# A change to a kernel

A Trainium2 kernel in raw Bass. Each change is traced through the code before it is run; then its result is given, and at the end why.

## The inputs

From the reference program:

~~~python
kernel_name = 'mk_prb_d1_jaxref_r4_a5697a'
_drawn_inputs = setup_inputs
def setup_inputs(seed: int=0):
    np.random.seed(seed)
    _w = jnp.asarray
    def _L0_attn_setup():
        import jax, jax.numpy as jnp
        import numpy as np
        DIM = 256
        B, N = (8, 1024)
        EPS = 1e-06
        key = jax.random.key(seed)
        k1, k2, k3, k4 = jax.random.split(key, 4)
        x = jax.random.normal(k1, (B, N, DIM), dtype=jnp.float32)
        s = 1.0 / np.sqrt(DIM)
        W_qkv = jax.random.uniform(k2, (3 * DIM, DIM), jnp.float32, -s, s)
        W_out = jax.random.uniform(k3, (DIM, DIM), jnp.float32, -s, s)
        b_out = jax.random.uniform(k4, (DIM,), jnp.float32, -s, s)
        return {'x': x, 'W_qkv': W_qkv, 'W_out': W_out, 'b_out': b_out}
    _L0_attn_in = _L0_attn_setup()
    def _L0_ffn_setup():
        import jax, jax.numpy as jnp
        import numpy as np
        B, T, C = (2, 128, 256)
        I = 1024
        E = 8
        K = 2
        key = jax.random.key(seed)
        ks = jax.random.split(key, 8)
        s = 0.02
        return {'x': jax.random.normal(ks[0], (B, T, C), jnp.float32), 'Wr1': jax.random.normal(ks[1], (C, C // 4), jnp.float32) * s, 'br1': jnp.zeros((C // 4,), jnp.float32), 'Wr2': jax.random.normal(ks[2], (C // 4, E), jnp.float32) * s, 'br2': jnp.zeros((E,), jnp.float32), 'Ws1': jax.random.normal(ks[3], (C, I), jnp.float32) * s, 'bs1': jnp.zeros((I,), jnp.float32), 'Ws2': jax.random.normal(ks[4], (I, C), jnp.float32) * s, 'bs2': jnp.zeros((C,), jnp.float32), 'We1': jax.random.normal(ks[5], (E, C, I), jnp.float32) * s, 'be1': jnp.zeros((E, I), jnp.float32), 'We2': jax.random.normal(ks[6], (E, I, C), jnp.float32) * s, 'be2': jnp.zeros((E, C), jnp.float32)}
    _L0_ffn_in = _L0_ffn_setup()
    _d = {'L0_attn_x': _L0_attn_in['x'], 'L0_attn_W_qkv': _L0_attn_in['W_qkv'], 'L0_attn_W_out': _L0_attn_in['W_out'], 'L0_attn_b_out': _L0_attn_in['b_out'], 'L0_ffn_Wr1': _L0_ffn_in['Wr1'], 'L0_ffn_br1': _L0_ffn_in['br1'], 'L0_ffn_Wr2': _L0_ffn_in['Wr2'], 'L0_ffn_br2': _L0_ffn_in['br2'], 'L0_ffn_Ws1': _L0_ffn_in['Ws1'], 'L0_ffn_bs1': _L0_ffn_in['bs1'], 'L0_ffn_Ws2': _L0_ffn_in['Ws2'], 'L0_ffn_bs2': _L0_ffn_in['bs2'], 'L0_ffn_We1': _L0_ffn_in['We1'], 'L0_ffn_be1': _L0_ffn_in['be1'], 'L0_ffn_We2': _L0_ffn_in['We2'], 'L0_ffn_be2': _L0_ffn_in['be2']}
    _x0 = _d['L0_attn_x']
    _d['L0_attn_x'] = jax.random.normal(jax.random.fold_in(jax.random.key(seed), 1), (8, 512, 256), dtype=_x0.dtype)
    del _x0
    return _d
def setup_inputs(seed=0):
    import zlib
    import numpy as np
    out = dict(_drawn_inputs(seed))
    spreads = {'L0_ffn_br1': (0.0, 0.1),
     'L0_ffn_br2': (0.0, 0.1),
     'L0_ffn_bs1': (0.0, 0.1),
     'L0_ffn_bs2': (0.0, 0.1),
     'L0_ffn_be1': (0.0, 0.35),
     'L0_ffn_be2': (0.0, 0.1)}
    factors = {'L0_attn_W_qkv': 3.697, 'L0_attn_W_out': 3.624}
    for name, (base, spread) in spreads.items():
        noise = np.random.default_rng([zlib.crc32(name.encode()), seed]).standard_normal(out[name].shape)
        drawn = base * np.exp(spread * noise) if base else spread * noise
        out[name] = jnp.asarray(drawn.astype(out[name].dtype))
    for name, factor in factors.items():
        out[name] = (out[name] * factor).astype(out[name].dtype)
    return out
~~~

## The kernel

This version passes the check below. Parts that the changes do not touch are left out, as marked.

~~~python
import concourse.bass as bass
from concourse import mybir
from contextlib import ExitStack
P = 128
ROWS, C, I, E = 4096, 256, 1024, 8
NB, SEQ = 8, 512
TB = SEQ // P
NG = ROWS // P
HID = C // 4
TILE = 256
NT = (2 * ROWS + E * (TILE - 1)) // TILE
NS = ROWS // TILE
N1 = NS // 2
N2 = N1 + NT
NALL = NT + NS
COLS = NT * 2
# ... lines 17 to 24 left out
def build_program(nc, x, wts, wa, wr, br1, wr2, br2, b1, b2, bo, out):
    f32, f16, i32 = mybir.dt.float32, mybir.dt.float16, mybir.dt.int32
    ALU, ACT, AX = mybir.AluOpType, mybir.ActivationFunctionType, mybir.AxisListType
# ... lines 28 to 40 left out
    with ctx:
        def sem(name):
            return ctx.enter_context(nc.semaphore(name))
        def sem2(name):
            return [sem(name + "_even"), sem(name + "_odd")]
        def sb(stack, name, shape, dt):
            return stack.enter_context(nc.sbuf_tensor(name, shape, dt))
# ... lines 48 to 50 left out
        xt = sb(ctx, "tile_rows_T", [P, 2, 4, TILE], f16)
        list_i = sb(ctx, "list_rows", [P, COLS], i32)
# ... lines 53 to 75 left out
        half = sb(pa, "half", [P, 1], f16)
# ... lines 77 to 80 left out
        sd = sb(pa, "std", [P, 2, TB], f32)
# ... lines 82 to 87 left out
        b2b = sb(ctx, "b2_rows", [P, E + 1, C], f32)
        yg = sb(ctx, "expert_rows", [P, 2, 4, C], f32)
        ysb = sb(ctx, "y_rows", [P, 2, 2 * C], f32)
        base_o = yg[:, 1, :, :].rearrange("p (q h) c -> p q (h c)", q=2)
# ... lines 92 to 95 left out
        def carve(shape, dt, parts=P):
            n = 1
            for d in shape:
                n *= d
            words = n * (1 if dt == f16 else 2)
            ap = scratch[0:parts, at[0]:at[0] + words]
            at[0] += words + words % 2
            if dt != f16:
                ap = ap.bitcast(dt)
            if len(shape) == 2:
                ap = ap.rearrange("p (a b) -> p a b", b=shape[1])
            elif len(shape) == 3:
                ap = ap.rearrange("p (a b c) -> p a b c", b=shape[1], c=shape[2])
            return ap
        Wa = carve([2, 2, CHUNK], f16)
        xs = carve([2, TB * C], f32)
        xo = carve([2, TB * C], f32)
        L = carve([NG, E], f32)
        tm = carve([NT * E], f32)
        tb = carve([NG, E], f32)
        M1, M2 = carve([NG, E], f32), carve([NG, E], f32)
        cx = carve([NG + 1, E], f16)
        iota_e, iota_m = carve([NG, E], f32), carve([E, 16], f32)
        br2s = carve([E], f32)
        assert at[0] <= 8 * 2 * CHUNK
        at[0] = 8 * 2 * CHUNK
        oh = carve([4 * TB, P + COLS], f16)
# ... lines 123 to 129 stand in the diff
        posf, pint = carve([NG, 2], f32), carve([3, NG * 2], i32)
        before, ones = carve([P], f16), carve([P], f16)
        ranks = carve([NG + 1, E], f32)
        assert at[0] <= (NCH - SCR) * 2 * CHUNK
        ta = tm[:, 0:NG * E].rearrange("p (g e) -> p g e", e=E)
        cmp_m = tm[:, 0:E * 16].rearrange("p (e m) -> p e m", m=16)
        cmp_j = tm[0:1, 0:NT * E].rearrange("p (j e) -> p j e", e=E)
        bank = [ctx.enter_context(nc.psum_tensor(f"bank{i}", [P, 512], f32)) for i in range(8)]
        Q_B = (0, 1)
        KV_B = (2, 3)
# ... lines 140 to 145 stand in the diff
            return bank[i][:, :].bitcast(f16)
        consts_up, small_in, b2_in, bsum_done = sem("consts_up"), sem("small_in"), sem("b2_in"), sem("bsum_done")
        w_in, wo_in, w_hi, w_lo = sem2("weight_loaded"), sem2("opening_weight_loaded"), sem("weight_hi_done"), sem("weight_lo_done")
        wr_hi, wr_lo = sem("router_weight_hi"), sem("router_weight_lo")
        x_in, xo_in, rows_st, base_st = sem2("x_loaded"), sem2("x_again_loaded"), sem2("rows_stored"), sem2("base_stored")
        stats_d, aggr_d, var_d, sd_d = sem("bn_stats_done"), sem("mean_var_step"), sem("var_done"), sem("std_done")
        nw_d, xn_d, xhi_d, xlo_d = sem("newton_step"), sem("normed_done"), sem("normed_hi_done"), sem("normed_lo_done")
        tr_d, xth_d, xtl_d = sem("transposed"), sem("xT_hi_done"), sem("xT_lo_done")
        hid_d, r_d, lg_ps, lg_d = sem("router_hidden_done"), sem("router_relu_done"), sem("logits_product"), sem("logits_done")
        q_ps, qr_d, q_hi, q_lo = sem("q_product"), sem("q_relu_done"), sem("q_hi_done"), sem("q_lo_done")
        kv_ps, kr_d, kv_hi, kv_lo = sem("kv_product"), sem("k_relu_done"), sem("kv_hi_done"), sem("kv_lo_done")
        kt_ps, kt_hi, kt_lo = sem("kvT_product"), sem("kvT_hi_done"), sem("kvT_lo_done")
        ko_ps, ko_hi, ko_lo = sem("kvo_product"), sem("kvo_hi_done"), sem("kvo_lo_done")
# ... lines 159 to 165 stand in the diff
        y_ps, y_ev, y_st = sem("down_product"), sem("down_evacuated"), sem2("y_stored")
        bs_in, bs_d = sem2("base_rows_in"), sem("base_added")
        idy_d, yg_in, cb, cb_d = sem2("gather_places_done"), sem2("expert_rows_in"), sem("combine_step"), sem("combined")
        lt_in, lt, lt_d, lt_st = sem2("late_base_in"), sem("late_step"), sem("late_combined"), sem2("late_stored")
# ... lines 170 to 173 left out
        def _(sp):
# ... lines 175 to 180 left out
            for dst, src in ((Wrf[:, :, :], wr), (wr2s[:, :], wr2), (br1s[:, :], br1), (b1s[:, :], b1),
                             (br2s, br2.to_broadcast([P, E]))):
# ... lines 183 to 217 left out
            sp.dma_start(b2b[:, :, :].rearrange("p e c -> p (e c)"),
                         b2.to_broadcast([P, (E + 1) * C])).then_inc(b2_in, 16)
            sp.dma_start(bob, bo.to_broadcast([P, C])).then_inc(b2_in, 16)
            def chunks(J):
                for i in range(2):
                    sp.wait_ge(w_lo, J * 2 + (CH_OPEN + 1 + i))
                    sp.dma_start(stage[:, i, :], wts[ds(J * 2 + (CH_OPEN + i), 1)].rearrange("a p n -> (a p) n")).then_inc(wo_in[i], 16)
            def opening(g, q, ahead, chunks_ahead=True):
                J = g * 2 + q
                sp.wait_ge(bs_d, J + 1)
                sp.wait_ge(base_st[0], NB // 2 * 16)
                sp.wait_ge(base_st[1], NB // 2 * 16)
                sp.dma_start(base_o[:, q, :], shared(base_s, g, q)).then_inc(bs_in[q], 16)
                if ahead:
                    sp.wait_ge(tr3_d, J + 3)
                    sp.dma_start(xg[:, q, :, :].rearrange("p h n -> p (h n)"), shared(rows_s, g + 1, q)).then_inc(xo_rows[q], 16)
                if chunks_ahead:
                    chunks(J + 1)
                sp.wait_ge(bs_d, J + 3)
                sp.dma_start(shared(base_s, g, q), ysb[:, q, :]).then_inc(y_st[q], 16)
# ... lines 238 to 272 left out
            with sp.Fori(0, N1 // 2 - 1) as g:
# ... lines 274 to 282 left out
        def _(pool):
            for q in range(2):
                pool.dma_start(stage[:, q, :], wa[q]).then_inc(w_in[q], 16)
            for q in range(2):
                pool.sem_inc(rows_st[q], 16)
                pool.sem_inc(y_st[q], 16)
# ... lines 289 to 295 stand in the diff
            pool.memset(ident[:, :], 0.0)
            pool.memset(before, 1.0)
# ... lines 298 to 305 stand in the diff
            pool.affine_select(out=before, in_=before, compare_op=ALU.is_gt, fill=0.0,
                               base=0, pattern=[[1, P]], channel_multiplier=-1)
            def count(dst, pattern, base=0, by_partition=0):
                return pool.iota(dst, pattern=pattern, base=base, channel_multiplier=by_partition,
                                 allow_small_or_imprecise_dtypes=True)
            count(iota_e, [[0, NG], [1, E]])
            count(iota_m, [[0, E], [TILE, 16]])
            count(iota_j, [[1, NT], [0, E]])
            count(iota_p, [[1, P]])
            count(iota_c, [[1, COLS]])
            count(tok, [[SEQ, NB], [1, TB]], base=-(ROWS // 2), by_partition=TB).then_inc(consts_up, 1)
            with pool.Fori(0, CH_OPEN // 2) as g:
# ... lines 318 to 321 left out
            pool.wait_ge(list_d, 1)
            def gather(g, q):
                j = g * 2 + q
                pool.wait_ge(tr3_d, j + (N1 + 1))
                pool.tensor_copy(idxc[:, q, :], list_i[:, ds(j * 2, 2)]).then_inc(idx_d, 1)
# ... lines 327 to 368 left out
        def _(act):
            A = nc.scalar.activation
            def split_hi(q, turn, dst, loaded=w_in):
                act.wait_ge(loaded[q], turn * 16 + 16)
                A(dst, stage[:, q, :], ACT.Copy, scale=S_W).then_inc(w_hi, 1)
            def std(b, q):
                act.wait_ge(var_d, b + 1)
                A(sd[:, q, :], ve[:, q, :], ACT.Sqrt).then_inc(sd_d, 1)
            def x_hi(b, q, turn):
                act.wait_ge(xn_d, b + 1)
                act.wait_ge(rows_st[q], turn * 16 + 16)
                A(xhl[:, q, :, 0, :], xn[:, :, :], ACT.Copy).then_inc(xhi_d, 1)
            def xT_hi(b, q):
                act.wait_ge(tr_d, b * 2 + 1)
                A(xT[:, q, 0, :, :].rearrange("p c n -> p (c n)"), bank16(KV_B[0]), ACT.Copy).then_inc(xth_d, 1)
            def router(b):
                act.wait_ge(hid_d, b + 1)
                A(rr[:, :], bank[N_B][0:HID, :], ACT.Relu, bias=br1s[:, 0:1], scale=1.0 / (S_X * S_W)).then_inc(r_d, 1)
            def xT_lo(b, q):
                act.wait_ge(tr_d, b * 2 + 2)
                A(xT[:, q, 1, :, :].rearrange("p c n -> p (c n)"), bank16(KV_B[1]), ACT.Copy).then_inc(xtl_d, 1)
            def q_part(b, h):
                act.wait_ge(q_ps, b * 2 + h + 1)
                A(qr[:, h, :], bank[Q_B[h]][:, :], ACT.Relu, scale=SC).then_inc(qr_d, 1)
                act.wait_ge(qr_d, b * 2 + h + 1)
                A(qs[:, 0, h, :], qr[:, h, :], ACT.Copy, bias=EPS * S_Q).then_inc(q_hi, 1)
            def kv_part(b, t):
                act.wait_ge(kv_ps, b * 4 + t + 1)
                A(kr[:, t % 2, :], bank[KV_B[t % 2]][:, 0:C], ACT.Relu, scale=SC).then_inc(kr_d, 1)
                A(vs[:, 0, t, :], bank[KV_B[t % 2]][:, C:2 * C], ACT.Copy, scale=SC)
                act.wait_ge(kr_d, b * 4 + t + 1)
                A(ks[:, 0, t, :], kr[:, t % 2, :], ACT.Copy, bias=EPS * S_Q).then_inc(kv_hi, 1)
            def kvT_hi(b):
                act.wait_ge(kt_ps, b + 1)
                A(kvT[:, 0, :, :], bank[KT_B][:, :].rearrange("p (h d) -> p h d", h=2), ACT.Copy,
                  scale=S_KV / (S_Q * S_Q)).then_inc(kt_hi, 1)
            def kvo_hi(b):
                act.wait_ge(ko_ps, b + 1)
                for h in range(2):
                    ins = A(kvo[:, 0, h, 0:C + 1], bank[KO_B[h]][:, 0:C + 1], ACT.Copy, scale=1.0 / S_W)
# ... lines 409 to 421 stand in the diff
                x_hi(b + 2, q, g + 1)
                kv_part(b + 1, 2)
                chunk(b, 0)
                kv_part(b + 1, 3)
                chunk(b, 1)
# ... lines 427 to 429 left out
                q_part(b + 1, 1)
            act.preload_act_table(ACT.Sqrt)
            std(0, 0)
# ... lines 433 to 443 stand in the diff
                if t == 1:
                    x_hi(1, 1, 0)
            q_part(0, 0)
# ... lines 447 to 449 left out
            with act.Fori(0, NB // 2 - 1) as g:
# ... lines 451 to 458 left out
            chunk(b, 0)
            kv_part(b + 1, 2)
            chunk(b, 1)
            kv_part(b + 1, 3)
            chunk(b, 2)
# ... lines 464 to 466 left out
            chunk(b, 1)
            kvT_hi(b)
            rows_T(0, 0)
            chunk(b, 2)
# ... lines 471 to 478 stand in the diff
                        act.wait_ge(up_ps, J * 4 + k + 1)
                        act.wait_ge(h_lo, J * 4 + k + 1)
                        for i in range(2):
                            ins = A(hb[:, k, i * TILE:(i + 1) * TILE], bank[UP_B[k]][:, i * TILE:(i + 1) * TILE], ACT.Silu,
                                    bias=b1s[:, ds(eb + (2 * k + i), 1)], scale=1.0 / (S_X * S_W))
                        ins.then_inc(h_d, 1)
                    if k > 0:
# ... lines 486 to 517 stand in the diff
            rows_T(N1 + 1, 1)
            with act.Fori(0, NT // 2) as g:
                for q in range(2):
                    j = g * 2 + (1 + q)
                    silus(j + N1, 1 - q, act.value_load(et[0:1, 2, ds(j, 1)], min_val=0, max_val=8 * E))
                    rows_T(j + (N1 + 1), q)
            with act.Fori(0, N1 // 2 - 1) as g:
                for u in range(2):
                    silus(g * 2 + (N2 + u), 1 - u, 0)
                    rows_T(g * 2 + (N2 + 1 + u), u)
            silus(NALL - 2, 1, 0)
            rows_T(NALL - 1, 0)
            silus(NALL - 1, 0, 0)
        @block.vector
        def _(dve):
            V = nc.vector
            steps = [0]
            def link(ins):
                steps[0] += 1
                ins.then_inc(chain, 1)
                dve.wait_ge(chain, steps[0])
            def split_lo(n, q, hi, lo):
                dve.wait_ge(w_hi, n + 1)
                V.scalar_tensor_tensor(out=lo, in0=stage[:, q, :], scalar=S_W, in1=hi,
                                       op0=ALU.mult, op1=ALU.subtract).then_inc(w_lo, 1)
            def chunk(b, i):
                c = b * 2 + i
                split_lo(c + 2, i % 2, chunk_of(c, 0), chunk_of(c, 1))
            def stats(b, q, turn):
                dve.wait_ge(x_in[q], turn * 16 + 16)
# ... lines 548 to 553 stand in the diff
                V.tensor_tensor(mv[:, 1, :], m0, m1, ALU.subtract)
                V.tensor_tensor(mv[:, 2, :], v0, v1, ALU.add).then_inc(aggr_d, 1)
                dve.wait_ge(aggr_d, b * 2 + 1)
                V.tensor_scalar(mu[:, q, :], mv[:, 0, :], 0.5, None, ALU.mult)
                V.tensor_tensor(mv[:, 3, :], mv[:, 1, :], mv[:, 1, :], ALU.mult)
                V.tensor_scalar(mv[:, 4, :], mv[:, 2, :], 1.0 / C, LN_EPS, ALU.mult, ALU.add).then_inc(aggr_d, 1)
                dve.wait_ge(aggr_d, b * 2 + 2)
                V.scalar_tensor_tensor(out=ve[:, q, :], in0=mv[:, 3, :], scalar=0.25, in1=mv[:, 4, :],
                                       op0=ALU.mult, op1=ALU.add).then_inc(var_d, 1)
            def norm(b, q, first=False):
                def step(ins, k):
                    ins.then_inc(nw_d, 1)
                    dve.wait_ge(nw_d, b * 5 + k)
                dve.wait_ge(sd_d, b + 1)
                step(V.reciprocal(nw[:, 0, :], sd[:, q, :]), 1)
                step(V.tensor_tensor(nw[:, 1, :], nw[:, 0, :], nw[:, 0, :], ALU.mult), 2)
                step(V.tensor_tensor(nw[:, 2, :], nw[:, 1, :], ve[:, q, :], ALU.mult), 3)
                step(V.tensor_scalar(nw[:, 3, :], nw[:, 2, :], -0.5 * S_X, 1.5 * S_X, ALU.mult, ALU.add), 4)
                step(V.tensor_tensor(rs[:, q, :], nw[:, 0, :], nw[:, 3, :], ALU.mult), 5)
                if not first:
                    dve.wait_ge(xlo_d, b)
                for t in range(TB):
                    ins = V.tensor_scalar(xn[:, t, :], xs[:, q, t * C:(t + 1) * C], mu[:, q, t:t + 1],
                                          rs[:, q, t:t + 1], ALU.subtract, ALU.mult)
                ins.then_inc(xn_d, 1)
            def x_lo(b, q):
                dve.wait_ge(xhi_d, b + 1)
                V.tensor_tensor(xhl[:, q, :, 1, :], xn[:, :, :], xhl[:, q, :, 0, :], ALU.subtract).then_inc(xlo_d, 1)
            def logits(b):
                dve.wait_ge(lg_ps, b + 1)
                V.tensor_tensor(L[:, ds(b * TB, TB), :], bank[N_B][:, 0:TB * E].rearrange("p (t e) -> p t e", e=E),
                                br2s.rearrange("p (a e) -> p a e", a=1).to_broadcast([P, TB, E]), ALU.add).then_inc(lg_d, 1)
            def q_part(b, h):
                dve.wait_ge(q_hi, b * 2 + h + 1)
                V.scalar_tensor_tensor(out=qs[:, 1, h, :], in0=qr[:, h, :], scalar=EPS * S_Q, in1=qs[:, 0, h, :],
                                       op0=ALU.add, op1=ALU.subtract).then_inc(q_lo, 1)
            def kv_part(b, t):
# ... lines 591 to 593 left out
                V.scalar_tensor_tensor(out=ks[:, 1, t, :], in0=kr[:, t % 2, :], scalar=EPS * S_Q, in1=ks[:, 0, t, :],
                                       op0=ALU.add, op1=ALU.subtract).then_inc(kv_lo, 1)
            def kvT_lo(b):
                dve.wait_ge(kt_hi, b + 1)
                V.scalar_tensor_tensor(out=kvT[:, 1, :, :], in0=bank[KT_B][:, :].rearrange("p (h d) -> p h d", h=2),
                                       scalar=S_KV / (S_Q * S_Q), in1=kvT[:, 0, :, :],
                                       op0=ALU.mult, op1=ALU.subtract).then_inc(kt_lo, 1)
            def kvo_lo(b):
                dve.wait_ge(ko_hi, b + 1)
                for h in range(2):
                    ins = V.scalar_tensor_tensor(out=kvo[:, 1, h, 0:C + 1], in0=bank[KO_B[h]][:, 0:C + 1], scalar=1.0 / S_W,
                                                 in1=kvo[:, 0, h, 0:C + 1], op0=ALU.mult, op1=ALU.subtract)
                ins.then_inc(ko_lo, 1)
            def attend(b, q, turn, tiles=range(TB)):
                if tiles[0] == 0:
                    dve.wait_ge(xo_in[q], turn * 16 + 16)
                for t in tiles:
                    num = bank[N_B if t % 2 == 0 else KT_B]
# ... lines 612 to 614 left out
                    V.reciprocal(zz[:, 1, t:t + 1], zz[:, 0, t:t + 1]).then_inc(z_d, 1)
                    dve.wait_ge(z_d, b * 4 + t + 1)
                    V.scalar_tensor_tensor(out=xo[:, q, t * C:(t + 1) * C], in0=num[:, 0:C], scalar=zz[:, 1, t:t + 1],
                                           in1=xo[:, q, t * C:(t + 1) * C], op0=ALU.mult, op1=ALU.add).then_inc(n_d, 1)
# ... lines 619 to 624 stand in the diff
                kv_part(b + 1, 1)
                logits(b + 1)
                x_lo(b + 2, q)
                kv_part(b + 1, 2)
                attend(b, q, g, (0, 1))
                kv_part(b + 1, 3)
                attend(b, q, g, (2, 3))
                chunk(b, 0)
                q_part(b + 1, 0)
# ... lines 634 to 648 stand in the diff
                if t == 1:
                    x_lo(1, 1)
            for h in range(2):
                q_part(0, h)
            with dve.Fori(0, NB // 2 - 1) as g:
# ... lines 654 to 662 left out
            chunk(b, 0)
# ... lines 664 to 666 left out
            for h in range(2):
                chunk(b, 1 + h)
                q_part(b + 1, h)
            b = NB - 1
            chunk(b, 1)
            kvT_lo(b)
# ... lines 673 to 680 stand in the diff
            def choose(best, mask, first_at):
                link(V.tensor_reduce(best, L, AX.X, ALU.max))
                link(V.tensor_tensor(ta, L, over_e(best), ALU.is_equal))
                link(V.scalar_tensor_tensor(out=ta, in0=ta, scalar=-float(E), in1=iota_e, op0=ALU.mult, op1=ALU.add))
                link(V.tensor_reduce(first_at, ta, AX.X, ALU.min))
                link(V.tensor_tensor(mask, ta, over_e(first_at), ALU.is_equal))
            def choices():
# ... lines 688 to 702 stand in the diff
                link(V.tensor_scalar_add(den, uu, 1.0))
                link(V.reciprocal(wc[:, :, 0], den))
                link(V.tensor_tensor(wc[:, :, 1], uu, wc[:, :, 0], ALU.mult))
            def places():
                link(V.tensor_tensor(cmp_m, ranks[:, NG, :].rearrange("p (e a) -> p e a", a=1).to_broadcast([P, E, 16]),
                                     iota_m, ALU.is_gt))
                link(V.tensor_reduce(cum[:, 0, E:2 * E], cmp_m, AX.X, ALU.add))
                for k, (s, d) in zip((1, 2, 4), ((0, 1), (1, 2), (2, 0))):
                    link(V.tensor_tensor(cum[:, d, E:2 * E], cum[:, s, E:2 * E], cum[:, s, E - k:2 * E - k], ALU.add))
                link(V.tensor_tensor(cmp_j, iota_j,
                                     cum[0:1, 0, E:2 * E].rearrange("p (a e) -> p a e", a=1).to_broadcast([1, NT, E]), ALU.is_ge))
                link(V.tensor_reduce(ej[:, 0, :], cmp_j, AX.X, ALU.add))
                link(V.tensor_scalar_min(ej[:, 1, :], ej[:, 0, :], float(E - 1)))
                for k, by in enumerate((1, CE, 8)):
                    link(V.tensor_scalar(et[:, k, 0:NT], ej[:, 1, :], float(by), float(by), ALU.mult, ALU.add))
                link(V.scalar_tensor_tensor(out=tb, scalar=float(TILE), in1=ranks[:, 0:NG, :],
                                            in0=cum[:, 0, E - 1:2 * E - 1].rearrange("p (a e) -> p a e", a=1).to_broadcast([P, NG, E]),
                                            op0=ALU.mult, op1=ALU.add))
                for s, mask in enumerate((M1, M2)):
                    link(V.tensor_tensor(ta, mask, tb, ALU.mult))
                    link(V.tensor_reduce(posf[:, :, s], ta, AX.X, ALU.add))
                link(V.tensor_copy(pos_i[:, :], posf.rearrange("p g s -> p (g s)")))
                link(V.tensor_scalar(pint[:, 0, :], pos_i[:, :], 1, P - 1, ALU.logical_shift_right, ALU.bitwise_and))
                link(V.tensor_scalar(pint[:, 1, :], pos_i[:, :], 8, 1, ALU.logical_shift_right, ALU.logical_shift_left))
                link(V.tensor_scalar(pint[:, 2, :], pos_i[:, :], 1, None, ALU.bitwise_and))
# ... lines 728 to 733 stand in the diff
                for k in range(4 * TB):
# ... lines 735 to 743 stand in the diff
                    V.scalar_tensor_tensor(out=hs[:, q, 1, 2 * k:2 * k + 2, :].rearrange("p i n -> p (i n)"), in0=hb[:, k, :],
                                           scalar=S_H, in1=hs[:, q, 0, 2 * k:2 * k + 2, :].rearrange("p i n -> p (i n)"),
                                           op0=ALU.mult, op1=ALU.subtract).then_inc(h_lo, 1)
            def y_rows(J, q, turn, b2_row):
                dve.wait_ge(y_ps, J + 1)
                dve.wait_ge(y_st[q], turn * 16 + 16)
                V.scalar_tensor_tensor(out=ysb[:, q, :].rearrange("p (h c) -> p h c", h=2),
                                       in0=bank[Y_B[q]][:, :].rearrange("p (h c) -> p h c", h=2),
                                       scalar=1.0 / (S_H * S_W), in1=b2_row.to_broadcast([P, 2, C]),
                                       op0=ALU.mult, op1=ALU.add).then_inc(y_ev, 1)
            def add_base(J, q, bs_turn, base):
                dve.wait_ge(y_ev, J + 3)
                dve.wait_ge(bs_in[q], bs_turn * 16 + 16)
                V.tensor_tensor(ysb[:, q, :], ysb[:, q, :], base[:, q, :], ALU.add).then_inc(bs_d, 1)
            def chunks(J):
                for i in range(2):
                    c = J * 2 + (CH_OPEN + i)
                    split_lo(c + 2, i, chunk_of(c, 0), chunk_of(c, 1))
            def opening(g, q, listing=None, chunks_after=True):
                J = g * 2 + q
                h_parts(J + 1, 1 - q)
                if chunks_after:
                    chunks(J)
                if listing is not None:
# ... lines 768 to 793 stand in the diff
            def expert_tile(g, q):
                j = g * 2 + q
                h_parts(j + (N1 + 1), 1 - q)
                ev = dve.value_load(et[0:1, 0, ds(j, 1)], min_val=0, max_val=E)
                y_rows(j + N1, q, g + N1 // 2, b2b[:, ds(ev, 1), :])
            with dve.Fori(0, NT // 2) as g:
# ... lines 800 to 802 left out
            def weigh(dst, late, f4, s, h):
                return V.scalar_tensor_tensor(out=dst, in0=yg[:, late, 2 * h + s, :],
                                              scalar=wc[:, :, :].rearrange("p g s -> p (g s)")[:, ds(f4 + (2 * h + s), 1)],
                                              in1=dst, op0=ALU.mult, op1=ALU.add)
            def closing(g, u, ahead):
                q = 1 - u
                i = g * 2 + u
                J = g * 2 + (N2 + u)
                if ahead:
                    h_parts(J + 1, 1 - q)
                y_rows(J, q, g + (N2 + u) // 2, b2b[:, 0:1, :])
# ... lines 814 to 838 left out
        def _(pe):
            mm = nc.tensor.matmul
# ... lines 841 to 922 left out
            pe.wait_ge(consts_up, 2)
# ... lines 924 to 933 left out
            with pe.Fori(0, NB // 2 - 1) as g:
# ... lines 935 to 937 left out
            def rows_T(J, q, turn, opening=False):
                if opening:
                    pe.wait_ge(xo_rows[q], turn * 16 + 16)
                else:
# ... lines 942 to 948 stand in the diff
                if pairs[0] == 0:
                    pe.wait_ge(xt_d, J + 1)
                for k in pairs:
                    if not first:
                        pe.wait_ge(h_d, J * 4 + (k - 3))
                    for i in range(2):
                        col = (2 * k + i) * P
                        for n, (c, a, m) in enumerate(cam):
                            ins = mm(bank[UP_B[k]][:, i * TILE:(i + 1) * TILE],
                                     Wt[:, ds(e4 + c, 1), a, col:col + P].rearrange("p a n -> p (a n)"),
                                     xt[:, q, 2 * m + c, :], start=(n == 0), stop=(n == 5))
                    ins.then_inc(up_ps, 1)
            def down(J, q, e4):
                pe.wait_ge(h_lo, J * 4 + 8)
                pe.wait_ge(y_ev, J + 1)
                for h in range(2):
                    for n, (i, a, m) in enumerate((i, a, m) for i in range(8) for a, m in THREE):
                        ins = mm(bank[Y_B[q]][:, h * C:(h + 1) * C], hs[:, q, a, i, h * P:(h + 1) * P],
                                 Wt[:, ds(e4 + (2 + i // 4), 1), m, i % 4 * C:(i % 4 + 1) * C].rearrange("p a n -> p (a n)"),
                                 start=(n == 0), stop=(n == 23))
                ins.then_inc(y_ps, 1)
            def expert_of(j):
                return pe.value_load(et[0:1, 1, ds(j, 1)], min_val=0, max_val=CE * E)
            b = NB - 1
# ... lines 973 to 1015 stand in the diff
            rows_T(N1 + 1, 1, 0)
            down(N1 - 1, 1, 0)
            with pe.Fori(0, NT // 2) as g:
                for q in range(2):
                    j = g * 2 + q
                    up(j + (N1 + 1), 1 - q, expert_of(j + 1))
                    rows_T(j + (N1 + 2), q, g + 1)
                    down(j + N1, q, expert_of(j))
            up(N2, 1, 0)
            rows_T(N2 + 1, 0, (N2 + 1 - N1) // 2)
            down(N2 - 1, 0, expert_of(NT - 1))
            with pe.Fori(0, N1 // 2 - 1) as g:
                for u in range(2):
                    J = g * 2 + (N2 + u)
                    up(J + 1, u, 0)
                    rows_T(J + 2, 1 - u, g + (N2 - N1 + u) // 2 + 1)
                    down(J, 1 - u, 0)
            up(NALL - 1, 0, 0)
            down(NALL - 2, 1, 0)
            down(NALL - 1, 0, 0)
# ... lines 1036 to 1065 left out
~~~

## The check

Each version is built for the chip and then run in the instruction-level simulator with its race detector on. The run must end, and the outputs must be finite and agree with the reference within bounds. A version can fail by a data race, a semaphore race, a deadlock, NaN or inf, wrong values, a read of memory that it has not written, or a refusal by the build. The simulator fills memory that was never written with NaN and refuses most reads of bytes that still belong to an earlier tile.

## Change 1, to the kernel above

~~~diff
--- before.py
+++ after.py
@@ -123,7 +123,6 @@
         prow, pcol = carve([NG * 2], f32), carve([NG * 2], f32)
         iota_p, iota_c = carve([P], f16), carve([COLS], f16)
         tok = carve([NG], f32)
-        list_f = carve([COLS], f32)
         sm = carve([12, NG], f32)
         cum = carve([4, 2 * E], f32)
         iota_j, ej = carve([NT, E], f32, 1), carve([2, NT], f32, 1)
@@ -140,6 +139,7 @@
         KT_B = 4
         KO_B = (5, 6)
         N_B = 7
+        T_B, R_B = Q_B
         UP_B = (2, 3, 5, 6)
         Y_B = (4, 7)
         def bank16(i):
@@ -159,7 +159,7 @@
         n_ps, n_d, den_d, z_d = sem("num_product"), sem("attended"), sem("den_done"), sem("z_done")
         chain, rexp, dif_d, cx_d = sem("route_step"), sem("route_exp"), sem("route_dif"), sem("chosen_done")
         rank_d, rank_read, route_d = sem("rank_done"), sem("rank_read"), sem("route_done")
-        oh_d, tab_ps, tab_d, list_d = sem("one_hots_done"), sem("list_product"), sem("list_added"), sem("list_done")
+        oh_d, tab_ps, list_d = sem("one_hots_done"), sem("list_product"), sem("list_done")
         xo_rows, xg_in = sem2("opening_rows_in"), sem2("tile_rows_in")
         idx_d, tr3_d, xt_d = sem("gather_rows_done"), sem("tile_transposed"), sem("tile_T_done")
         up_ps, h_d, h_hi, h_lo = sem("up_product"), sem("silu_done"), sem("hidden_hi_done"), sem("hidden_lo_done")
@@ -289,7 +289,7 @@
                 pool.sem_inc(idy_d[q], 1)
             pool.sem_inc(n_d, 4)
             pool.sem_inc(idx_d, N1)
-            pool.sem_inc(tab_d, 1)
+            pool.sem_inc(tab_ps, 1)
             for s in (tr3_d, y_ev, bs_d, cb_d, lt_d):
                 pool.sem_inc(s, 2)
             pool.sem_inc(h_lo, 4)
@@ -298,8 +298,7 @@
             pool.memset(ones, 1.0)
             pool.memset(cx[:, NG, :], 0.0)
             pool.memset(cum, 0.0)
-            pool.memset(half[:, :], 0.5)
-            pool.memset(list_f, float(ROWS // 2)).then_inc(consts_up, 1)
+            pool.memset(half[:, :], 0.5).then_inc(consts_up, 1)
             pool.wait_ge(consts_up, 1)
             pool.affine_select(out=ident[:, :], in_=ident[:, :], compare_op=ALU.not_equal, fill=1.0,
                                base=0, pattern=[[-1, P]], channel_multiplier=1).then_inc(consts_up, 1)
@@ -409,13 +408,13 @@
                 ins.then_inc(ko_hi, 1)
             def rows_T(J, q):
                 act.wait_ge(tr3_d, J + 3)
-                A(xt[:, q, :, :].rearrange("p s n -> p (s n)"), bank16(Q_B[q]), ACT.Copy).then_inc(xt_d, 1)
+                A(xt[:, q, :, :].rearrange("p s n -> p (s n)"), bank16(T_B), ACT.Copy).then_inc(xt_d, 1)
             def chunk(b, i):
                 split_hi(i % 2, b + (1 + i // 2), chunk_of(b * 2 + i, 0))
             def batch(b, q, g):
-                std(b + 2, q)
                 kvT_hi(b)
                 router(b + 1)
+                std(b + 2, q)
                 kv_part(b + 1, 0)
                 kvo_hi(b)
                 kv_part(b + 1, 1)
@@ -433,11 +432,11 @@
             act.wait_ge(small_in, 80)
             A(Wr[:, 0, :, :], Wrf[:, :, :], ACT.Copy, scale=S_W).then_inc(wr_hi, 1)
             x_hi(0, 0, 0)
-            std(1, 1)
             for q in range(2):
                 split_hi(q, 0, Wa[:, q, 0, :])
             xT_hi(0, 0)
             xT_lo(0, 0)
+            std(1, 1)
             router(0)
             for t in range(TB):
                 kv_part(0, t)
@@ -471,8 +470,7 @@
             kvo_hi(b)
             rows_T(1, 1)
             act.preload_act_table(ACT.Silu)
-            for i in (3, 4, 5):
-                chunk(b, i)
+            chunk(b, 3)
             def silus(J, q, eb):
                 for k in range(5):
                     if k < 4:
@@ -486,32 +484,36 @@
                         act.wait_ge(h_d, J * 4 + k)
                         A(hs[:, q, 0, 2 * k - 2:2 * k, :].rearrange("p i n -> p (i n)"), hb[:, k - 1, :],
                           ACT.Copy, scale=S_H).then_inc(h_hi, 1)
-            def opening(g, q, chunks=True):
+            def opening(g, q):
                 J = g * 2 + q
                 silus(J + 1, 1 - q, 0)
-                if chunks:
-                    opening_chunks(J)
+                opening_chunks(J)
                 rows_T(J + 2, q)
             def opening_chunks(J):
                 for i in range(2):
                     split_hi(i, J, chunk_of(J * 2 + (CH_OPEN + i), 0), wo_in)
             act.wait_ge(n_d, NB * 4 + 4)
             silus(0, 0, 0)
+            for i in (4, 5):
+                chunk(b, i)
+            silus(1, 1, 0)
+            rows_T(2, 0)
             act.preload_act_table(ACT.Exp)
             act.wait_ge(dif_d, 1)
-            A(tb, ta, ACT.Exp).then_inc(rexp, 1)
+            A(tb, tb, ACT.Exp).then_inc(rexp, 1)
+            A(sm[:, 5, :], sm[:, 4, :], ACT.Exp).then_inc(rexp, 1)
             act.wait_ge(dif_d, 2)
-            A(sm[:, 5, :], sm[:, 4, :], ACT.Exp).then_inc(rexp, 1)
-            act.wait_ge(dif_d, 3)
             A(sm[:, 9, :], sm[:, 8, :], ACT.Exp, scale=0.5).then_inc(rexp, 1)
             act.preload_act_table(ACT.Silu)
-            for q in range(2):
-                opening(0, q)
+            opening_chunks(0)
+            opening(0, 1)
             with act.Fori(1, N1 // 2 - 1) as g:
                 for q in range(2):
                     opening(g, q)
-            act.wait_ge(list_d, 1)
-            opening(N1 // 2 - 1, 0)
+            silus(N1 - 1, 1, 0)
+            act.wait_ge(tab_ps, 5)
+            opening_chunks(N1 - 2)
+            rows_T(N1, 0)
             opening_chunks(N1 - 1)
             act.wait_ge(route_d, 1)
             silus(N1, 0, act.value_load(et[0:1, 2, 0:1], min_val=0, max_val=8 * E))
@@ -548,6 +550,7 @@
                 for t in range(TB):
                     ins = V.bn_stats(st[:, q, t, :], xs[:, q, t * C:(t + 1) * C])
                 ins.then_inc(stats_d, 1)
+            def variance(b, q):
                 dve.wait_ge(stats_d, b + 1)
                 m0, v0, m1, v1 = (st[:, q, :, k] for k in (1, 2, 4, 5))
                 V.tensor_tensor(mv[:, 0, :], m0, m1, ALU.add)
@@ -619,6 +622,7 @@
             def batch(b, q, g):
                 stats(b + 2, q, g + 1)
                 kvT_lo(b)
+                variance(b + 2, q)
                 norm(b + 2, q)
                 kv_part(b + 1, 0)
                 kvo_lo(b)
@@ -634,15 +638,17 @@
                 chunk(b, 1)
                 q_part(b + 1, 1)
             stats(0, 0, 0)
+            variance(0, 0)
             norm(0, 0, first=True)
             dve.wait_ge(wr_hi, 1)
             V.scalar_tensor_tensor(out=Wr[:, 1, :, :], in0=Wrf[:, :, :], scalar=S_W, in1=Wr[:, 0, :, :],
                                    op0=ALU.mult, op1=ALU.subtract).then_inc(wr_lo, 1)
             x_lo(0, 0)
-            stats(1, 1, 0)
-            norm(1, 1)
             for q in range(2):
                 split_lo(q, q, Wa[:, q, 0, :], Wa[:, q, 1, :])
+            stats(1, 1, 0)
+            variance(1, 1)
+            norm(1, 1)
             logits(0)
             for t in range(TB):
                 kv_part(0, t)
@@ -673,8 +679,7 @@
             chunk(b, 2)
             kvo_lo(b)
             attend(b, 1, b // 2)
-            for i in (3, 4, 5):
-                chunk(b, i)
+            chunk(b, 3)
             def over_e(small):
                 return small.rearrange("p (g a) -> p g a", a=1).to_broadcast([P, NG, E])
             m1, a1, m2, a2, d2, x2, z, g2, dd, uu, den, tmp = (sm[:, k, :] for k in range(12))
@@ -688,15 +693,15 @@
                 dve.wait_ge(lg_d, NB)
                 dve.wait_ge(consts_up, 3)
                 choose(m1, M1, a1)
-                V.tensor_tensor(ta, L, over_e(m1), ALU.subtract).then_inc(dif_d, 1)
-                dve.wait_ge(rexp, 1)
-                link(V.tensor_reduce(tmp, tb, AX.X, ALU.add))
-                link(V.reciprocal(z, tmp))
+                link(V.tensor_tensor(tb, L, over_e(m1), ALU.subtract))
                 link(V.scalar_tensor_tensor(out=L, in0=M1, scalar=-1e30, in1=L, op0=ALU.mult, op1=ALU.add))
                 choose(m2, M2, a2)
                 V.tensor_tensor(d2, m2, m1, ALU.subtract).then_inc(dif_d, 1)
                 V.tensor_tensor(cx[:, 0:NG, :], M1, M2, ALU.add).then_inc(cx_d, 1)
+            def gates():
                 dve.wait_ge(rexp, 2)
+                link(V.tensor_reduce(tmp, tb, AX.X, ALU.add))
+                link(V.reciprocal(z, tmp))
                 link(V.tensor_tensor(g2, x2, z, ALU.mult))
                 V.tensor_tensor(dd, g2, z, ALU.subtract).then_inc(dif_d, 1)
                 dve.wait_ge(rexp, 3)
@@ -728,6 +733,7 @@
                 link(V.tensor_copy(prow, pint[:, 0, :]))
                 V.tensor_tensor(pcol, pint[:, 1, :], pint[:, 2, :], ALU.add).then_inc(route_d, 1)
             def one_hots(m):
+                dve.wait_ge(tab_ps, m + 1)
                 V.tensor_tensor(oh[:, :, 0:P], iota_p.rearrange("p (a n) -> p a n", a=1).to_broadcast([P, 4 * TB, P]),
                                 prow[:, ds(m * (4 * TB), 4 * TB)].rearrange("p (k a) -> p k a", a=1).to_broadcast([P, 4 * TB, P]),
                                 ALU.is_equal)
@@ -735,9 +741,6 @@
                     ins = V.tensor_scalar(oh[:, k, P:], iota_c, pcol[:, ds(m * (4 * TB) + k, 1)],
                                           tok[:, ds(m * (2 * TB) + k // 2, 1)], ALU.is_equal, ALU.mult)
                 ins.then_inc(oh_d, 1)
-            def add_list(m, q):
-                dve.wait_ge(tab_ps, m + 1)
-                V.tensor_tensor(list_f, bank[Q_B[1 - q]][:, 0:COLS], list_f, ALU.add).then_inc(tab_d, 1)
             def h_parts(J, q):
                 for k in range(4):
                     dve.wait_ge(h_hi, J * 4 + k + 1)
@@ -768,26 +771,32 @@
                     one_hots(listing)
                 y_rows(J, q, g, b2b[:, 0:1, :])
                 add_base(J, q, g, base_o)
-                if listing is not None:
-                    add_list(listing, q)
             h_parts(0, 0)
+            for i in (4, 5):
+                chunk(b, i)
             choices()
+            h_parts(1, 1)
             dve.wait_ge(b2_in, 32)
             V.tensor_tensor(b2b[:, 0, :], b2b[:, 0, :], bob, ALU.add).then_inc(bsum_done, 1)
             dve.wait_ge(bsum_done, 1)
-            opening(0, 0)
+            y_rows(0, 0, 0, b2b[:, 0:1, :])
+            gates()
+            add_base(0, 0, 0, base_o)
+            chunks(0)
+            h_parts(2, 0)
             dve.wait_ge(rank_d, 1)
-            V.tensor_copy(ranks.rearrange("p g e -> p (g e)"), bank[Q_B[1]][:, 0:(NG + 1) * E]).then_inc(rank_read, 1)
+            V.tensor_copy(ranks.rearrange("p g e -> p (g e)"), bank[R_B][:, 0:(NG + 1) * E]).then_inc(rank_read, 1)
             dve.wait_ge(rank_read, 1)
-            opening(0, 1)
+            chunks(1)
             places()
             dve.wait_ge(route_d, 1)
+            y_rows(1, 1, 0, b2b[:, 0:1, :])
+            add_base(1, 1, 0, base_o)
             with dve.Fori(1, N1 // 2 - 1) as g:
                 for q in range(2):
                     opening(g, q, listing=g * 2 + (q - 2))
-            dve.wait_ge(tab_d, 5)
-            V.tensor_copy(list_i[:, :], list_f).then_inc(list_d, 1)
-            dve.wait_ge(list_d, 1)
+            dve.wait_ge(tab_ps, 5)
+            V.tensor_scalar_add(list_i[:, :], bank[R_B][:, 0:COLS], float(ROWS // 2)).then_inc(list_d, 1)
             opening(N1 // 2 - 1, 0)
             chunks(N1 - 1)
             opening(N1 // 2 - 1, 1, chunks_after=False)
@@ -942,7 +951,7 @@
                     pe.wait_ge(xg_in[q], turn * 32 + 32)
                 for s in range(4):
                     for h in range(2):
-                        ins = nc.tensor.transpose(bank16(Q_B[q])[:, s * TILE + h * P:s * TILE + (h + 1) * P],
+                        ins = nc.tensor.transpose(bank16(T_B)[:, s * TILE + h * P:s * TILE + (h + 1) * P],
                                                   xg[:, q, h, s * P:(s + 1) * P], ident[:, :])
                 ins.then_inc(tr3_d, 1)
             def up(J, q, e4, first=False, pairs=range(4)):
@@ -973,43 +982,43 @@
             kvT_product(b)
             pe.wait_ge(q_hi, b * 2 + 2)
             rows_T(0, 0, 0, opening=True)
-            rows_T(1, 1, 0, opening=True)
             kvo_product(b)
             pe.wait_ge(w_lo, 2 + CE)
             up(0, 0, 0, first=True, pairs=(0, 1))
+            rows_T(1, 1, 0, opening=True)
             num_product(b, range(TB), False)
             up(0, 0, 0, first=True, pairs=(2, 3))
-            def opening(g, q, listing):
-                J = g * 2 + q
+            def ranks_product():
+                pe.wait_ge(cx_d, 1)
+                mm(bank[R_B][:, 0:(NG + 1) * E], before, cx.rearrange("p g e -> p (g e)"), start=True, stop=False)
+                for t in range(NG):
+                    n = NG - t
+                    ins = mm(bank[R_B][:, (t + 1) * E:(NG + 1) * E].rearrange("p (n e) -> p n e", e=E), ones,
+                             cx[:, t:t + 1, :].to_broadcast([P, n, E]), start=False, stop=(t == NG - 1))
+                ins.then_inc(rank_d, 1)
+            def list_product(m, first=False, last=False):
+                pe.wait_ge(oh_d, m + 1)
+                for k in range(4 * TB):
+                    ins = mm(bank[R_B][:, 0:COLS], oh[:, k, 0:P], oh[:, k, P:], start=(first and k == 0),
+                             stop=(last and k == 4 * TB - 1))
+                ins.then_inc(tab_ps, 1)
+            def opening(J, q, turn, between=None):
                 up(J + 1, 1 - q, 0)
-                pe.wait_ge(tab_d, g * 2 + (q - 1))
-                rows_T(J + 2, q, g + 1, opening=True)
+                if between is not None:
+                    between()
+                rows_T(J + 2, q, turn, opening=True)
                 down(J, q, 0)
-                pe.wait_ge(oh_d, listing + 1)
-                for k in range(4 * TB):
-                    ins = mm(bank[Q_B[1 - q]][:, 0:COLS], oh[:, k, 0:P], oh[:, k, P:], start=(k == 0), stop=(k == 4 * TB - 1))
-                ins.then_inc(tab_ps, 1)
-            up(1, 1, 0)
-            rows_T(2, 0, 1, opening=True)
-            down(0, 0, 0)
-            pe.wait_ge(cx_d, 1)
-            mm(bank[Q_B[1]][:, 0:(NG + 1) * E], before, cx.rearrange("p g e -> p (g e)"), start=True, stop=False)
-            for t in range(NG):
-                n = NG - t
-                ins = mm(bank[Q_B[1]][:, (t + 1) * E:(NG + 1) * E].rearrange("p (n e) -> p n e", e=E), ones,
-                         cx[:, t:t + 1, :].to_broadcast([P, n, E]), start=False, stop=(t == NG - 1))
-            ins.then_inc(rank_d, 1)
-            up(2, 0, 0)
-            pe.wait_ge(rank_read, 1)
-            rows_T(3, 1, 1, opening=True)
-            down(1, 1, 0)
-            with pe.Fori(1, N1 // 2 - 1) as g:
-                for q in range(2):
-                    opening(g, q, g * 2 + (q - 2))
+            opening(0, 0, 1)
+            opening(1, 1, 1, between=ranks_product)
+            opening(2, 0, 2)
+            opening(3, 1, 2, between=lambda: list_product(0, first=True))
+            with pe.Fori(2, N1 // 2 - 1) as g:
+                for q in range(2):
+                    opening(g * 2 + q, q, g + 1, between=lambda: list_product(g * 2 + (q - 3)))
             up(N1 - 1, 1, 0)
-            pe.wait_ge(tab_d, 5)
+            list_product(3, last=True)
+            down(N1 - 2, 0, 0)
             rows_T(N1, 0, 0)
-            down(N1 - 2, 0, 0)
             pe.wait_ge(w_lo, 2 + NCH)
             pe.wait_ge(route_d, 1)
             up(N1, 0, expert_of(0))
~~~

### Trace

1. The diff, in order.
 - `list_f` leaves the scratch area.
 - `T_B, R_B = Q_B` names bank 0 for tile transposes and bank 1 for ranks and list.
 - Semaphore `tab_d` goes; `tab_ps` takes its initial increment of 1. The `consts_up` increment moves to the `half` memset.
 - ACT: `rows_T` reads `T_B`; `std` moves later; chunks 4 and 5 follow `silus(0)`; `silus(1)` and `rows_T(2)` precede the exps; the tail waits `tab_ps` 5.
 - DVE: `variance` splits from `stats`; `choices` splits into `choices` and `gates`; `one_hots` waits `tab_ps`; `add_list` goes; `list_i` comes from PSUM; the opening is spelled out.
 - PE: one transpose bank, `rows_T(1)` moved, ranks product and list products between `up` and `rows_T`, one accumulation over four list products.

2. Constants: TILE = 256, NS = 16, N1 = 8, NT = 10232 // 256 = 39, N2 = 47, COLS = 78. Removing `list_f` only shrinks the carve. Its memset was the last before `consts_up`; `half` now is. Nothing printed still uses `list_f`.

3. Can `rows_T(J)` overwrite bank 0 before ACT has copied tile J-1? PE `rows_T` waits only on its rows. `up(J-1)` waits `xt_d` >= J and precedes it in each place:
 - `rows_T(1)` follows `up(0, pairs=(0, 1))`, which waits `xt_d` 1.
 - `rows_T(2)` follows `up(1)`, waiting for 2; `rows_T(5)` follows `up(4)`, waiting for 5.
 - `rows_T(8)` follows `up(7)`, waiting for 8. The later loops keep `up(J+1)` before `rows_T(J+2)`.
 The first transpose waits `q_hi` 16, and ACT's bank reads for q precede those increments through `qr_d`. Bank 0 is safe. For `xt[:, q]`, ACT waits `tr3_d` J+3. That transpose comes after `up(J-2)` on PE, where matmuls complete in program order (the Trainium skill, TensorE page).

4. Does the moved `rows_T(1)` stall the start? PE: `rows_T(0)`, `kvo_product`, `w_lo` 6, `up(0)` halves around `rows_T(1)` and `num_product`. ACT: `rows_T(0,0)`, `chunk(b, 2)`, `kvo_hi`, `rows_T(1,1)`, `chunk(b, 3)`, then `n_d`. The first half of `up(0)` needs only `xt_d` 1, and `first=True` skips `h_d`. No cycle appears.

5. Who else touches bank 1?
 - The ranks product starts after `cx_d` 1, long after the q reads of step 3.
 - DVE copies `ranks` after `rank_d` 1 and waits `rank_read` 1 itself. PE no longer waits for that copy.
 - `list_product(0)` waits `oh_d` 1, raised by `one_hots(0)` in DVE's loop after that wait. The copy is therefore ordered before the product.
 - The final DVE read waits `tab_ps` 5, and no later printed line writes bank 1.

6. Accumulation: PE runs `list_product(0, first=True)` in opening 3. In the loop at g = 2, `g * 2 + (q - 3)` gives 1 and 2; then comes 3 with `last=True`. Only product 0 at k = 0 has start. The Trainium skill (PSUM page) says such a matmul clears bits over its whole bank, and later ones without it add where bits are set. Transposes clear only bank 0, since `rows_T` now writes `T_B` alone. The first write covers columns 0 to 77 on 128 partitions, so the stale rank values are overwritten. Every list place sums to `tok` or 0, and adding 2048 restores what `list_f`'s initial value gave. The fp32 PSUM read with int32 SBUF output is legal on VectorE.

7. `tab_ps` by hand: Pool gives 1. `one_hots(0)` waits 1, `one_hots(1)` waits 2, `one_hots(2)` 3, `one_hots(3)` 4. Product m needs `oh_d` m+1, so product 0 cannot supply the first wait; only Pool can. Product m then makes it m+2, ending at 5. Rewriting `oh` is held until product m-1 has read it. DVE one_hots run at J = 2, 3, 4, 5; PE products stand after `up(4)`, `up(5)`, `up(6)`, `up(7)`. DVE's `h_parts` before them need `up(3)` through `up(6)`. Each is issued ahead of the product it enables, so this closes.

8. Opening order across engines.
 - ACT: `silus(0)`, chunks 4 and 5, `silus(1)`, `rows_T(2)`, exps, `opening_chunks(0)`, `silus(2)`, `opening_chunks(1)`, `rows_T(3)`.
 - DVE: `h_parts(0)`, chunks 4 and 5, `choices`, `h_parts(1)`, `y_rows(0)`, `gates`, `add_base(0)`, `chunks(0)`, `h_parts(2)`, ranks, `chunks(1)`, `places`, `y_rows(1)`, `add_base(1)`.
 - PE: `up(1)`, `rows_T(2)`, `down(0)`, `up(2)`, ranks, `rows_T(3)`, `down(1)`.
 `y_rows(0)` needs `down(0)`, which needs `h_lo` 8 = 4 + 4 from `h_parts(0)`. ACT's last exp waits `dif_d` 2 from `gates`, whose inputs need nothing of `silus(2)`. SP's `chunks(1)` waits `w_lo` 23 and 24 = after DVE `chunks(0)`, then `bs_d` 3, met by `add_base(0)`. Only then does it load rows for tile 3, and `chunks(2)` waits 25 and 26. DVE reaches `chunks(1)` without `rows_T(3)`. No loop closes.

9. Router data: `tb` is written with `link` before `d2` raises `dif_d` to 1, so both exps see finished inputs. `choose` uses `ta`, never `tb`, and L may change since `tb` holds the difference. `gates` waits `rexp` 2 for both outputs, then `dd` raises `dif_d` to 2 and ACT raises `rexp` to 3. The index order of `sm` is unchanged: `d2` is 4, `x2` 5, `dd` 8, `uu` 9.

10. Do weight chunks overwrite scratch in use? `chunk_of` and `SCR` are left out. What is printed: ACT holds `opening_chunks(N1 - 2)` behind `tab_ps` 5, and DVE holds its matching `chunks` behind the same count. The final product has then read `oh`, and `one_hots` has read its constants. SP loads for `chunks(3)` need `w_lo` 27, from DVE's loop, which begins after `places`. The moved `gates` finishes before even DVE `chunks(0)`.

11. Batch reorder: DVE `stats`, `kvT_lo`, `variance`, `norm`; ACT `kvT_hi`, `router`, `std`. `kvT_lo` needs ACT's first item, and `norm` needs `std`, which needs `variance`. The hidden product for b+1 rests on earlier transposes. In the prologue, `xT_hi(0)` depends on `x_lo(0)`, issued before `norm(1)`. `xn` reuse still waits `xlo_d`. The Sqrt table remains active there, with only Copy and Relu between.

12. Tail: ACT `silus(7)`, `tab_ps` 5, chunks 6, `rows_T(8)`, chunks 7. PE `up(7)`, product 3, `down(6)`, `rows_T(8)`, then `w_lo` 38. `list_d` comes right after `tab_ps` 5 and releases the gather; its `tr3_d` 9 means tile 6. `down(6)` needs `h_lo` 32, from `h_parts(6)`. DVE does `h_parts(7)`, chunks 6 and chunks 7 before `h_parts(8)`, so `w_lo` reaches 38.

13. No fault found. The riskiest access is `list_product(0)` writing bank 1 without the former `rank_read` wait; `pe.wait_ge(oh_d, m + 1)` closes it through DVE. The left-out chunk mapping and SP prologue hold the remaining doubt. The forecast is a pass.

Verdict before the run: it passes the check (chance of passing: 88 in 100).

### Result

The version passed the check.

## Why change 1 passed

A near version failed with a data race:

~~~text
PsumBankConflict: PSUM bank conflict (core 0): Activation READ(bank0) and the earlier PE WRITE(bank0) both use PSUM bank 0, partitions 0-31, and nothing orders them: the earlier instruction is PE instruction #1084 and engine Activation is only synchronized with PE instructions through #1076.
Prior Instruction I-4059 :  PE Matmult out=[dt.float16@bank0_set+896:[[1024, 128], [1, 128]]] in=[dt.float16@ident_set:[[128, 128], [1, 128]], dt.float16@tile_rows_set+1920:[[2048, 128], [1, 128]]] start_tensor_calc=True stop_tensor_calc=True is_transpose=True tile_size=(128, 128) tile_position=(0, 0)  update:S[tile_transposed]++1
[cut]
~~~

From that version to this one:

~~~diff
--- before.py
+++ after.py
@@ -983,8 +983,8 @@
             pe.wait_ge(q_hi, b * 2 + 2)
             rows_T(0, 0, 0, opening=True)
-            rows_T(1, 1, 0, opening=True)
             kvo_product(b)
             pe.wait_ge(w_lo, 2 + CE)
             up(0, 0, 0, first=True, pairs=(0, 1))
+            rows_T(1, 1, 0, opening=True)
             num_product(b, range(TB), False)
             up(0, 0, 0, first=True, pairs=(2, 3))
~~~

The easiest break was the single transpose bank. `rows_T` now writes `bank16(T_B)`, bank 0, for every tile, and on PE it waits only for its rows. ACT's copy for tile 0 waits `tr3_d` 3: Pool's 2 plus one transpose group. Nothing in `rows_T` makes PE wait for that copy. The wait is in `up`: `pe.wait_ge(xt_d, J + 1)`, met at 1 only after ACT has copied tile 0. Here `up(0, 0, 0, first=True, pairs=(0, 1))` stands before `rows_T(1, 1, 0, opening=True)`.

The near version issued `rows_T(1)` directly after `rows_T(0)`. Its message names a PE write at bank 0 +896 from `tile_rows` +1920. That is q = 1, h = 1, s = 3 (1024 + 512 + 384), the last of the eight transposes of tile 1. ACT was synchronized only through #1076, eight before #1084, so the reader is likely tile 0's copy in `rows_T(0, 0)`; the message does not name its destination.

The rule is in the message and the Trainium skill's PSUM page: two engines on one bank and quadrant must be ordered. Later tiles keep `up(J+1)` before `rows_T(J+2)`. Bank 1 is ordered by `oh_d`, which DVE raises after its rank copy, and by `tab_ps` 5 before the final read.

On a chip. No chip run of this version is shown, and a pass in the simulator leaves that open.

The trace in hindsight. The forecast was right. Step 3 decided it: it named "`rows_T(1)` follows `up(0, pairs=(0, 1))`, which waits `xt_d` 1", exactly the order that the near version lacked. Step 13 ranked bank 1 as the riskiest access, while the near run broke on bank 0, which step 3 had already closed. The bank-1 and `tab_ps` counts recount: Pool's 1 plus four products gives 5. Step 10 rested partly on the left-out `chunk_of` and `SCR`, and step 8's chunk counts on the left-out `CH_OPEN`. The pass settles the trace's doubt about chunk mapping and SP prologue for the simulator only.

When two alternating PSUM banks become one, check that between each refill and the previous one the writing engine waits for the previous reader's completion, the hand-ordered first tiles included; a wait for the producer's inputs does this only where they are themselves ordered after that read, as `oh_d` is here and `xo_rows` is not.
